# A change to a kernel

A Trainium2 kernel in Tile for eight cores. Each change is traced through the code before it is run; then its result is given, and at the end why.

## The inputs

From the reference program:

~~~python
kernel_name = 'mk_early_fusion_d1_tok_img1024_r4_d589b7'
~~~

The reference program's inputs, by name, type and shape, before any split over the cores:

~~~text
x: bfloat16 [32, 96, 96, 3]
txt: bfloat16 [32, 128, 256]
L0_tok_W: bfloat16 [256, 768]
L0_tok_b: bfloat16 [256]
L0_attn_W_Q: bfloat16 [256, 256]
L0_attn_W_K: bfloat16 [256, 256]
L0_attn_W_V: bfloat16 [256, 256]
L0_ffn_g_info: bfloat16 [12, 2, 256]
L0_ffn_W_qkv: bfloat16 [256, 768]
L0_ffn_W_proj: bfloat16 [256, 256]
L0_ffn_b_proj: bfloat16 [256]
~~~

## The kernel

This version passes the check below.

~~~python
import numpy as np
import ml_dtypes
from concourse import mybir, bass
from concourse.libnrt import PhysicalAddress, get_dma_mask_from_physical, logical_to_physical_core_id
BF = mybir.dt.bfloat16
F32 = mybir.dt.float32
AF = mybir.ActivationFunctionType
ALU = mybir.AluOpType
AX = mybir.AxisListType
ET_ = mybir.EngineType
S = 164
SA = slice(100, 228)
def acol(bi):
    return slice(100, 164) if bi == 0 else slice(0, 64)
def bcol(bi):
    return slice(0, 100) if bi == 0 else slice(64, 164)
def babs(bi):
    return slice(0, 100) if bi == 0 else slice(228, 328)
def sabs(bi):
    return slice(164 * bi, 164 * bi + 164)
NA = 64
NB = 100
REG = 5
LIMIT = 150.0
def input_shard_spec():
    c8 = ("core_a", "core_b", "hbm")
    return {"x": (c8, None, None, None), "txt": (c8, None, None)}
def _consts():
    bf = ml_dtypes.bfloat16
    ident = np.eye(128, dtype=np.float32)
    maskA = np.full((128, 128), -1e30, np.float32)
    for bi in range(2):
        for q in range(64):
            maskA[bi * 64 + q, bi * 64 : bi * 64 + q + 1] = 0
    maskB = np.zeros((128, 2, S), np.float32)
    for q in range(NB):
        maskB[q, 0, q + 1 : NB] = -1e30
        maskB[q, 1, NA + q + 1 :] = -1e30
    maskB = maskB.reshape(128, 2 * S)
    brow = np.zeros((128, 128), np.float32)
    brow[0, 0:36] = 1
    brow[0, 64:100] = 1
    bones = np.zeros((128, 8), np.float32)
    for h in range(8):
        bones[h * 16 : (h + 1) * 16, h] = 1
    c1 = np.concatenate([maskA, maskB, brow, bones], 1).astype(bf)
    pen = np.zeros((128, 6), np.float32)
    reg = np.zeros((128, 6), np.float32)
    cw = np.ones((128, 6, 2), np.float32)
    for bi in range(2):
        pen[bi * 64 : bi * 64 + REG, 0:2] = -1e30
        reg[bi * 64 : bi * 64 + REG, 0:2] = 1
        cw[bi * 64 : bi * 64 + REG, 0:2] = 0.5
    pen[NB:, 2:] = -1e30
    coef = np.zeros((128, 128), np.float32)
    coef[0] = 0.9
    coef[1] = -0.1
    ke = ((np.arange(128) // 16) % 2 == 0).astype(np.float32)[:, None]
    eps = np.full((128, 1), 1e-5, np.float32)
    f = np.concatenate([ident, pen, reg, cw.reshape(128, 12), coef, ke, 1 - ke, eps], 1).astype(np.float32)
    return c1, f
def kernel(tc, ins, outs):
    nc = tc.nc
    out = outs[0]
    V, A, G, T, SP = nc.vector, nc.scalar, nc.gpsimd, nc.tensor, nc.sync
    c1n, fn = _consts()
    c1d = nc.inline_tensor(c1n)
    fd = nc.inline_tensor(fn)
    with tc.sbuf_pool(name="sb", bufs=1) as pool, tc.sbuf_pool(name="wk", bufs=3) as wk, tc.psum_pool(name="ps", bufs=1) as pp:
        def sb(shape, dt, name):
            return pool.tile(shape, dt, name=name)
        def psm(shape, dt=F32):
            return pp.tile(shape, dt, name="pm", tag="pm", bufs=4)
        def pss(shape, dt=F32):
            return pp.tile(shape, dt, name="pst", tag="pst", bufs=2)
        A.preload_act_table_set("natural_log_exp_and_others")
        ident_t = sb([128, 128], BF, "ident_t")
        c1 = sb([128, c1n.shape[1]], BF, "c1")
        cf = sb([128, fn.shape[1]], F32, "cf")
        xi = [sb([72, 16, 48], BF, f"xi{i}") for i in range(2)]
        txA = sb([128, 2, 256], BF, "txA")
        txB = sb([NB, 4, 256], BF, "txB")
        tokW = sb([128, 2, 768], BF, "tokW")
        wq = sb([128, 2, 256], BF, "wq")
        wk_ = sb([128, 2, 256], BF, "wk_")
        wv = sb([128, 2, 256], BF, "wv")
        wqkv = sb([128, 2, 768], BF, "wqkv")
        wp = sb([128, 2, 256], BF, "wp")
        wps = sb([128, 4, 2, 256], BF, "wps")
        G.memset(wps[:], 0.0)
        gb = sb([128, 256], BF, "gb")
        bp = sb([128, 256], BF, "bp")
        tb = sb([1, 256], BF, "tb")
        xT = sb([128, 6, 256], BF, "xT")
        G.memset(ident_t[:], 1.0)
        G.affine_select(out=ident_t[:], in_=ident_t[:], pattern=[[-1, 128]], compare_op=ALU.is_equal, fill=0.0, base=0, channel_multiplier=1)
        G.memset(txA[:], 0.0)
        x, txt = ins["x"], ins["txt"]
        xv = x.rearrange("b (n p) (m q) c -> m (b n) p (q c)", p=16, q=16)
        A.dma_start(out=txB[:], in_=txt[:, 28:128, :].rearrange("b t d -> t b d"))
        SP.dma_start(out=tokW[:], in_=ins["L0_tok_W"].rearrange("(c p) k -> p c k", p=128))
        for m in range(6):
            [A, SP][m % 2].dma_start(out=xi[m // 3][24 * (m % 3) : 24 * (m % 3) + 24], in_=xv[m])
        for bi in range(2):
            G.dma_start(out=txA[64 * bi + 36 : 64 * bi + 64], in_=txt.rearrange("(p i) t d -> i t p d", i=2)[bi, 0:28])
        SP.dma_start(out=cf[:], in_=fd[:, :])
        A.dma_start(out=wq[:], in_=ins["L0_attn_W_Q"].rearrange("(c p) k -> p c k", p=128))
        SP.dma_start(out=wk_[:], in_=ins["L0_attn_W_K"].rearrange("(c p) k -> p c k", p=128))
        G.dma_start(out=tb[:], in_=ins["L0_tok_b"].rearrange("(o k) -> o k", o=1))
        SP.dma_start(out=c1[:], in_=c1d[:, :])
        SP.dma_start(out=wv[:], in_=ins["L0_attn_W_V"].rearrange("(c p) k -> p c k", p=128))
        G.dma_start(out=gb[:], in_=ins["L0_ffn_g_info"][0, 0:1, :].broadcast_to([128, 256]))
        SP.dma_start(out=wqkv[:], in_=ins["L0_ffn_W_qkv"].rearrange("(c p) k -> p c k", p=128))
        SP.dma_start(out=wp[:], in_=ins["L0_ffn_W_proj"].rearrange("(c p) k -> p c k", p=128))
        wpv = ins["L0_ffn_W_proj"].rearrange("(g j d) k -> j d g k", g=4, j=4)
        for cls in range(2):
            for j in range(4):
                SP.dma_start(out=wps[32 * j + 16 * cls : 32 * j + 16 * cls + 16, :, cls], in_=wpv[j])
        G.dma_start(out=bp[:], in_=ins["L0_ffn_b_proj"].rearrange("(o k) -> o k", o=1).broadcast_to([128, 256]))
        ident = ident_t[:]
        maskA = c1[:, 0:128]
        maskB = c1[:, 128 : 128 + 2 * S].rearrange("p (b s) -> p b s", b=2)
        brow = c1[0:1, 456:584]
        bones = c1[:, 584:592]
        identf = cf[:, 0:128]
        pen = cf[:, 128:134]
        regm = cf[:, 134:140]
        cw = cf[:, 140:152].rearrange("p (t c) -> p t c", c=2)
        coef = cf[0:2, 152:280]
        ke = cf[:, 280:281]
        ko = cf[:, 281:282]
        eps = cf[:, 282:283]
        v2A = sb([128, 2, 16, 16], BF, "v2A")
        v2B = sb([NB, 4, 16, 16], BF, "v2B")
        dots = sb([128, 6, 64], F32, "dots")
        mv = [sb([128, 6, 2], F32, f"mv{l}") for l in range(2)]
        G.memset(xT[:], 0.0)
        G.memset(mv[0][:], 1.0)
        G.memset(mv[1][:], 1.0)
        G.memset(dots[:], 1.0)
        hA = sb([128, 2, 256], F32, "hA")
        h2A = sb([128, 2, 256], F32, "h2A")
        h2B = sb([NB, 4, 256], F32, "h2B")
        lnT = sb([128, 2, 2, 2 * S], BF, "lnT")
        ln2T = sb([128, 2, 2, 2 * S], BF, "ln2T")
        rstd = [sb([128, 6], F32, f"rstd{l}") for l in range(2)]
        def ln_stats(l, t, src, n):
            st = wk.tile([128, 6], F32, name="st", bufs=6)
            V.bn_stats(out=st[:n], in_=src)
            V.bn_aggr(out=mv[l][:n, t], in_=st[:n])
        def ln_rstd(l, ts):
            A.activation(rstd[l][:, ts], mv[l][:, ts, 1], AF.Ln, bias=eps)
            A.activation(rstd[l][:, ts], rstd[l][:, ts], AF.Exp, scale=-0.5)
        def ln_out(l, t, src, n, evac):
            xn = wk.tile([128, 256], BF, name="xn", bufs=6)
            V.tensor_scalar(xn[:n], src, mv[l][:n, t, 0:1], rstd[l][:n, t : t + 1], op0=ALU.subtract, op1=ALU.mult)
            pt = psm([128, 2, 128], BF)
            for c in range(2):
                T.transpose(pt[:, c, :n], xn[:n, c * 128 : (c + 1) * 128], ident[:n, :n])
            dst = [lnT, ln2T][l]
            if t < 2:
                d, s = dst[:, :, t, SA], pt[:]
            else:
                d, s = dst[:, :, (t - 2) // 2, babs(t % 2)], pt[:, :, :NB]
            if evac is A:
                A.activation(d, s, AF.Copy)
            else:
                V.tensor_copy(out=d, in_=s)
        for b in range(4):
            ln_stats(0, 2 + b, txB[:, b], NB)
        ln_rstd(0, slice(2, 6))
        for b in range(4):
            ln_out(0, 2 + b, txB[:, b], NB, [V, A][b % 2])
        WT = sb([128, 6, 256], BF, "WT")
        for half in range(2):
            pt = pss([128, 3, 2, 128], BF)
            for kk in range(3):
                for o in range(2):
                    k = half * 3 + kk
                    T.transpose(pt[:, kk, o], tokW[:, o, k * 128 : (k + 1) * 128], ident)
            if half:
                A.activation(WT[:, half * 3 : half * 3 + 3], pt[:].rearrange("p k o c -> p k (o c)"), AF.Copy)
            else:
                V.tensor_copy(out=WT[:, half * 3 : half * 3 + 3], in_=pt[:].rearrange("p k o c -> p k (o c)"))
        for i in range(2):
            pt = psm([128, 6, 72], BF)
            xf = xi[i][:].rearrange("p a b -> p (a b)")
            for k in range(6):
                T.transpose(pt[:, k], xf[:, k * 128 : (k + 1) * 128], ident[0:72, 0:72])
            for mm_ in range(3):
                m = 3 * i + mm_
                o = xT[:].rearrange("p k (b u) -> p k b u", b=4)[:, :, :, m : m + 31 : 6]
                s = pt[:, :, 24 * mm_ : 24 * mm_ + 24].rearrange("p k (b n) -> p k b n", b=4)
                if mm_ == 1:
                    A.activation(o, s, AF.Copy)
                else:
                    V.tensor_copy(out=o, in_=s)
        for p in range(2):
            ph = psm([128, 256])
            T.matmul(ph[:], brow, tb[:], start=True, stop=False)
            for k in range(6):
                T.matmul(ph[:], xT[:, k, 128 * p : 128 * p + 128], WT[:, k], start=False, stop=k == 5)
            V.tensor_add(hA[:, p], ph[:], txA[:, p])
            ln_stats(0, p, hA[:, p], 128)
            ln_rstd(0, slice(p, p + 1))
            ln_out(0, p, hA[:, p], 128, V)
        WQT = sb([128, 2, 256], BF, "WQT")
        WKT = sb([128, 2, 256], BF, "WKT")
        for w, wt in ((wq, WQT), (wk_, WKT)):
            pt = pss([128, 2, 2, 128], BF)
            for d in range(2):
                for i in range(2):
                    T.transpose(pt[:, d, i], w[:, i, d * 128 : (d + 1) * 128], ident)
            A.activation(wt[:], pt[:].rearrange("p k o c -> p k (o c)"), AF.Copy)
        M = sb([128, 2, 256], BF, "M")
        pm = psm([128, 2, 256])
        for i in range(2):
            for d in range(2):
                T.matmul(pm[:, i], WQT[:, d, i * 128 : (i + 1) * 128], WKT[:, d], start=d == 0, stop=d == 1)
        A.activation(M[:], pm[:], AF.Copy, scale=1.0 / 16.0)
        GT = sb([128, 2, 2, 2 * S], BF, "GT")
        vA = sb([128, 2, 256], BF, "vA")
        vB = sb([NB, 4, 256], BF, "vB")
        qT = sb([128, 2, 2, 2 * S], BF, "qT")
        kE = sb([128, 2, 2, 2 * S], BF, "kE")
        kO = sb([128, 2, 2, 2 * S], BF, "kO")
        q2 = sb([128, 2, 2, 2 * S], BF, "q2")
        k2 = sb([128, 2, 2, 2 * S], BF, "k2")
        wvg = sb([128, 2, 288], BF, "wvg")
        g2 = sb([128, 256], F32, "g2")
        gs = sb([128, 16], F32, "gs")
        gw = sb([128, 2, 256], F32, "gw")
        wg = sb([128, 2, 16], F32, "wg")
        def sim_weights():
            G.tensor_copy(out=wvg[:, :, 0:256], in_=wqkv[:, :, 512:768])
            G.tensor_tensor(g2[:], gb[:], gb[:], op=ALU.mult)
            V.tensor_reduce(out=gs[:], in_=g2[:].rearrange("p (h d) -> p h d", h=16), axis=AX.X, op=ALU.add)
            A.activation(gs[:], gs[:], AF.Ln)
            A.activation(gs[:], gs[:], AF.Exp, scale=-0.5)
            for c in range(2):
                G.tensor_tensor(gw[:, c], wqkv[:, c, 0:256], gb[:], op=ALU.mult)
            V.tensor_reduce(out=wg[:], in_=gw[:].rearrange("p c (h d) -> p c h d", h=16), axis=AX.X, op=ALU.add)
            for c in range(2):
                V.tensor_tensor(wg[:, c], wg[:, c], gs[:], op=ALU.mult)
            V.tensor_copy(out=wvg[:, :, 256:272], in_=wg[:])
            V.tensor_tensor(wvg[:, :, 272:288], wg[:], wvg[:, :, 256:272], op=ALU.subtract)
        def attn1(p):
            for j in range(2):
                pg = psm([128, 2 * S])
                for i in range(2):
                    T.matmul(pg[:], M[:, i, j * 128 : (j + 1) * 128], lnT[:, i, p], start=i == 0, stop=i == 1)
                if j:
                    A.activation(GT[:, j, p], pg[:], AF.Copy)
                else:
                    V.tensor_copy(out=GT[:, j, p], in_=pg[:])
            sA = psm([128, 128])
            T.matmul(sA[:], ident, maskA, start=True, stop=False)
            for c in range(2):
                T.matmul(sA[:], GT[:, c, p, SA], lnT[:, c, p, SA], start=False, stop=c == 1)
            sB = psm([128, 2, S])
            for bi in range(2):
                T.matmul(sB[:NB, bi], ident[:NB, :NB], maskB[:NB, bi], start=True, stop=False)
                for c in range(2):
                    T.matmul(sB[:NB, bi], GT[:, c, p, babs(bi)], lnT[:, c, p, sabs(bi)], start=False, stop=c == 1)
            nmA = wk.tile([128, 1], F32, name="nmA")
            nmB = wk.tile([NB, 2], F32, name="nmB")
            rs = wk.tile([128, 3], F32, name="rs")
            pA = wk.tile([128, 128], BF, name="pA")
            pB = wk.tile([NB, 2, S], BF, name="pB")
            V.tensor_reduce(out=nmA[:], in_=sA[:], axis=AX.X, op=ALU.max, negate=True)
            A.activation(pA[:], sA[:], AF.Exp, bias=nmA[:], accum_out=rs[:, 0:1])
            V.tensor_reduce(out=nmB[:], in_=sB[:NB], axis=AX.X, op=ALU.max, negate=True)
            for bi in range(2):
                A.activation(pB[:, bi], sB[:NB, bi], AF.Exp, bias=nmB[:, bi : bi + 1], accum_out=rs[:NB, 1 + bi : 2 + bi])
            for t in range(3):
                n = 128 if t == 0 else NB
                pv = psm([128, 256])
                for c in range(2):
                    l = lnT[:, c, p, SA] if t == 0 else lnT[:, c, p, babs(t - 1)]
                    T.matmul(pv[:n], l, wv[:, c], start=c == 0, stop=c == 1)
                A.activation(vA[:, p] if t == 0 else vB[:, 2 * p + t - 1], pv[:n], AF.Copy)
            pt = psm([128, 428], BF)
            T.transpose(pt[:, 0:128], pA[:], ident)
            for bi in range(2):
                T.transpose(pt[64 * bi : 64 * bi + 64, 128 : 128 + NB], pB[:, bi, acol(bi)], ident[:NB, :NB])
                T.transpose(pt[:NB, 228 + NB * bi : 328 + NB * bi], pB[:, bi, bcol(bi)], ident[:NB, :NB])
            PT = wk.tile([128, 428], BF, name="PT")
            V.tensor_copy(out=PT[:, 0:228], in_=pt[:, 0:228])
            V.tensor_copy(out=PT[:NB, 228:428], in_=pt[:NB, 228:428])
            ri = wk.tile([128, 3], F32, name="ri")
            V.reciprocal(ri[:, 0:1], rs[:, 0:1])
            V.reciprocal(ri[:NB, 1:3], rs[:NB, 1:3])
            po = psm([128, 256])
            T.matmul(po[:], PT[:, 0:128], vA[:, p], start=True, stop=True)
            V.scalar_tensor_tensor(h2A[:, p], po[:], ri[:, 0:1], hA[:, p], op0=ALU.mult, op1=ALU.add)
            for bi in range(2):
                b = 2 * p + bi
                po = psm([128, 256])
                T.matmul(po[:NB], PT[64 * bi : 64 * bi + 64, 128:228], vA[64 * bi : 64 * bi + 64, p], start=True, stop=False)
                T.matmul(po[:NB], PT[:NB, 228 + NB * bi : 328 + NB * bi], vB[:, b], start=False, stop=True)
                V.scalar_tensor_tensor(h2B[:, b], po[:NB], ri[:NB, 1 + bi : 2 + bi], txB[:, b], op0=ALU.mult, op1=ALU.add)
        def tiles(p):
            return [(p, h2A[:, p], 128), (2 + 2 * p, h2B[:, 2 * p], NB), (3 + 2 * p, h2B[:, 2 * p + 1], NB)]
        def ln2(p):
            for t, s, n in tiles(p):
                ln_stats(1, t, s, n)
            ln_rstd(1, slice(p, p + 1))
            ln_rstd(1, slice(2 + 2 * p, 4 + 2 * p))
            for k, (t, s, n) in enumerate(tiles(p)):
                ln_out(1, t, s, n, [V, A, A][k])
        def qkv(p):
            for j in range(2):
                pq = psm([128, 2 * S])
                for c in range(2):
                    T.matmul(pq[:], wqkv[:, c, j * 128 : (j + 1) * 128], ln2T[:, c, p], start=c == 0, stop=c == 1)
                V.tensor_copy(out=qT[:, j, p], in_=pq[:])
                A.activation(q2[:, j, p], pq[:], AF.Square)
                pk = psm([128, 2 * S])
                for c in range(2):
                    T.matmul(pk[:], wqkv[:, c, 256 + j * 128 : 256 + (j + 1) * 128], ln2T[:, c, p], start=c == 0, stop=c == 1)
                V.tensor_scalar(kE[:, j, p], pk[:], ke, None, op0=ALU.mult)
                A.activation(kO[:, j, p], pk[:], AF.Copy, scale=ko)
                A.activation(k2[:, j, p], pk[:], AF.Square)
            for t, _, n in tiles(p):
                pv = psm([128, 320])
                cols = SA if t < 2 else babs(t % 2)
                for c in range(2):
                    T.matmul(pv[:n, 0:288], ln2T[:, c, p, cols], wvg[:, c], start=c == 0, stop=c == 1)
                for z, sq in enumerate((q2, k2)):
                    for j in range(2):
                        o = 288 + 16 * z + 8 * j
                        T.matmul(pv[:n, o : o + 8], sq[:, j, p, cols], bones, start=True, stop=True)
                V.tensor_copy(out=dots[:n, t], in_=pv[:n, 256:320])
                d = v2A[:, t] if t < 2 else v2B[:, t - 2]
                V.tensor_copy(out=d, in_=pv[:n, 0:256].rearrange("p (h d) -> p h d", h=16))
        attn1(0)
        attn1(1)
        sim_weights()
        ln2(0)
        qkv(0)
        ln2(1)
        qkv(1)
        rq = sb([128, 6, 16], F32, "rq")
        cs = sb([128, 6, 16], F32, "cs")
        sp = sb([128, 2, 6], F32, "sp")
        sim = sb([128, 6], F32, "sim")
        ext = sb([128, 2], F32, "ext")
        mm = sb([2, 1], F32, "mm")
        every = sb([2, 8], F32, "every")
        gm = sb([2, 1], F32, "gm")
        A.activation(rq[:], dots[:, :, 32:48], AF.Ln)
        A.activation(rq[:], rq[:], AF.Exp, scale=-0.5)
        V.tensor_tensor(cs[:], dots[:, :, 0:16], dots[:, :, 16:32], op=ALU.add)
        V.tensor_tensor(cs[:], cs[:], rq[:], op=ALU.mult)
        V.tensor_reduce(out=sim[:], in_=cs[:], axis=AX.X, op=ALU.add)
        V.tensor_tensor(sp[:, 0], sim[:], pen, op=ALU.add)
        V.tensor_tensor(sp[:, 1], pen, sim[:], op=ALU.subtract)
        V.tensor_reduce(out=ext[:], in_=sp[:], axis=AX.X, op=ALU.max)
        px = psm([2, 128])
        T.transpose(px[:], ext[:], identf)
        V.tensor_reduce(out=mm[:], in_=px[:], axis=AX.X, op=ALU.max)
        nrm = sb([128, 1], F32, "nrm")
        nrm1 = sb([1, 1], F32, "nrm1")
        flag = sb([1, 1], mybir.dt.int32, "flag")
        V.tensor_reduce(out=nrm[:], in_=dots[:, :, 32:64], axis=AX.XY, op=ALU.max)
        pn = psm([1, 128])
        T.transpose(pn[:], nrm[:], identf)
        V.tensor_reduce(out=nrm1[:], in_=pn[:], axis=AX.X, op=ALU.max)
        V.tensor_scalar(flag[:], nrm1[:], LIMIT, None, op0=ALU.is_gt)
        recvA = sb([128, 8, 2, 256], BF, "recvA")
        recvB = sb([NB, 8, 4, 256], BF, "recvB")
        EA = [sb([128, 16, S], BF, f"EA{p}") for p in range(2)]
        EB = [sb([NB, 16, S], BF, f"EB{b}") for b in range(4)]
        mk = sb([128, 6, 2], F32, "mk")
        selw = sb([128, 6, 2], F32, "selw")
        vmA = [sb([128, 16, 2, 16], BF, f"vmA{p}") for p in range(2)]
        vmB = [sb([NB, 16, 2, 16], BF, f"vmB{b}") for b in range(4)]
        mr = [sb([128 if t < 2 else NB, 2, 16], BF, f"mr{t}") for t in range(6)]
        oT = sb([128, 2, 4, 2 * S], BF, "oT")
        h2bA = sb([128, 2, 256], F32, "h2bA")
        h2bB = sb([NB, 4, 256], F32, "h2bB")
        thr = sb([128, 1], F32, "thr")
        def h2b(t):
            return h2bA[:, t] if t < 2 else h2bB[:, t - 2]
        def bsum(t):
            return (None, t, 128) if t < 2 else (t % 2, (t - 2) // 2, NB)
        def expS(p, t, u):
            ps = pss([128, 2, 512])
            j = u // 2
            for r in range(2):
                rg = 32 * ((2 * u) % 4 + r)
                for e in range(2):
                    kk = kE if e == 0 else kO
                    if t == 0:
                        for bi in range(2):
                            T.matmul(ps[64 * bi : 64 * bi + 64, r, e * S : (e + 1) * S], kk[rg : rg + 32, j, p, 100 + 64 * bi : 164 + 64 * bi], qT[rg : rg + 32, j, p, sabs(bi)], start=True, stop=True)
                    else:
                        T.matmul(ps[:NB, r, e * S : (e + 1) * S], kk[rg : rg + 32, j, p, babs(t - 1)], qT[rg : rg + 32, j, p, sabs(t - 1)], start=True, stop=True)
            n = 128 if t == 0 else NB
            dst = EA[p] if t == 0 else EB[2 * p + t - 1]
            A.activation(dst[:, 4 * u : 4 * u + 4].rearrange("p (r e) s -> p r (e s)", r=2), ps[:n, :, 0 : 2 * S], AF.Exp, scale=0.25)
        def project(on, t, n, dst, res):
            pt = psm([128, 2, 128])
            for hf in range(2):
                for cls in range(2):
                    T.matmul(pt[:, hf, :n], on[:n, cls, hf], ident[:n, :n], start=cls == 0, stop=cls == 1)
            oTr = wk.tile([128, 2, 128], BF, name="oTr")
            A.activation(oTr[:, :, :n], pt[:, :, :n], AF.Copy)
            pj = psm([128, 256])
            for c in range(2):
                T.matmul(pj[:n], oTr[:, c, :n], wp[:, c], start=c == 0, stop=c == 1)
            V.tensor_tensor(dst, pj[:n], res, op=ALU.add)
        ones = sb([128, 128], BF, "ones")
        mneg = sb([128, 6, 2], F32, "mneg")
        dg = sb([128, 2, 6, 128], BF, "dg")
        onr = sb([128, 3, 2, 2, 2, 128], BF, "onr")
        G.memset(ones[:], 1.0)
        def robust():
            V.tensor_scalar(mneg[:], mk[:], -1.0, 1e30, op0=ALU.add, op1=ALU.mult)
            for t in range(6):
                for cls in range(2):
                    V.tensor_scalar(dg[:, cls, t], ident, mneg[:, t, cls : cls + 1], None, op0=ALU.mult)
            mkc = wk.tile([128, 2, 6], F32, name="mkc", bufs=1)
            V.tensor_copy(out=mkc[:], in_=selw[:].rearrange("p t c -> p c t"))
            with tc.For_i(0, 8) as it:
                p, j, cls = it // 4, (it // 2) % 2, it % 2
                d1 = lambda v: bass.ds(v, 1)
                qs = wk.tile([128, 2 * S], BF, name="qs", bufs=1)
                ks = [wk.tile([128, 2 * S], BF, name=f"ks{e}", bufs=1) for e in range(2)]
                V.tensor_copy(out=qs[:], in_=qT[:, d1(j), d1(p)].rearrange("p a b s -> p (a b s)"))
                V.tensor_copy(out=ks[0][:], in_=kE[:, d1(j), d1(p)].rearrange("p a b s -> p (a b s)"))
                V.tensor_copy(out=ks[1][:], in_=kO[:, d1(j), d1(p)].rearrange("p a b s -> p (a b s)"))
                dgA = wk.tile([128, 128], BF, name="dgA", bufs=1)
                V.tensor_copy(out=dgA[:], in_=dg[:, d1(cls), d1(p)].rearrange("p a b s -> p (a b s)"))
                vAs = wk.tile([128, 8, 16], BF, name="vAs", bufs=1)
                V.tensor_copy(out=vAs[:], in_=v2A[:, d1(p), bass.ds(j * 8, 8)].rearrange("p a h d -> p (a h) d"))
                dgB, vBs = [], []
                for bi in range(2):
                    dgB.append(wk.tile([NB, NB], BF, name=f"dgB{bi}", bufs=1))
                    V.tensor_copy(out=dgB[bi][:], in_=dg[:NB, d1(cls), d1(2 * p + (2 + bi)), :NB].rearrange("p a b s -> p (a b s)"))
                    vBs.append(wk.tile([NB, 8, 16], BF, name=f"vBs{bi}", bufs=1))
                    V.tensor_copy(out=vBs[bi][:], in_=v2B[:, d1(2 * p + bi), bass.ds(j * 8, 8)].rearrange("p a h d -> p (a h) d"))
                for tl in range(3):
                    n = 128 if tl == 0 else NB
                    parts = [(bi, 64 * bi, 64, slice(100 + 64 * bi, 164 + 64 * bi)) for bi in range(2)] if tl == 0 else [(tl - 1, 0, NB, babs(tl - 1))]
                    tt = p if tl == 0 else 2 * p + (1 + tl)
                    for uu in range(2):
                        ps = pss([128, 2, 512])
                        for r in range(2):
                            rg = 64 * uu + 32 * r
                            for e in range(2):
                                for bi, r0, m, cols in parts:
                                    o = ps[r0 : r0 + m, r, e * S : (e + 1) * S]
                                    T.matmul(o, qs[rg : rg + 32, cols], ks[e][rg : rg + 32, sabs(bi)], start=True, stop=False, skip_group_check=True)
                                    T.matmul(o[:, acol(bi)], ones[64 * bi : 64 * bi + 64, 0:m], dgA[64 * bi : 64 * bi + 64, 64 * bi : 64 * bi + 64], start=False, stop=False, skip_group_check=True)
                                    T.matmul(o[:, bcol(bi)], ones[:NB, 0:m], dgB[bi][:], start=False, stop=True, skip_group_check=True)
                        nm = wk.tile([128, 2, 2], F32, name="nmr")
                        rsr = wk.tile([128, 4], F32, name="rsr")
                        P = wk.tile([128, 4, S], BF, name="Pr")
                        sv = ps[:n, :, 0 : 2 * S].rearrange("p r (e s) -> p r e s", e=2)
                        V.tensor_reduce(out=nm[:n], in_=sv, axis=AX.X, op=ALU.max)
                        V.tensor_scalar(nm[:n], nm[:n], -0.25, None, op0=ALU.mult)
                        for z in range(4):
                            A.activation(P[:n, z], sv[:, z // 2, z % 2], AF.Exp, scale=0.25, bias=nm[:n, z // 2, z % 2 : z % 2 + 1], accum_out=rsr[:n, z : z + 1])
                        V.reciprocal(rsr[:n], rsr[:n])
                        V.tensor_tensor(rsr[:n], rsr[:n], mkc[:n, d1(cls), d1(tt)].rearrange("p a b -> p (a b)").broadcast_to([n, 4]), op=ALU.mult)
                        pt = psm([128, 2, 4, 128], BF)
                        PT = wk.tile([128, 2, 4, 128], BF, name="PTr")
                        for z in range(4):
                            for bi, r0, m, cols in parts:
                                T.transpose(pt[64 * bi : 64 * bi + 64, 0, z, :m], P[r0 : r0 + m, z, acol(bi)], ident[r0 : r0 + m, r0 : r0 + m])
                                T.transpose(pt[:NB, 1, z, r0 : r0 + m], P[r0 : r0 + m, z, bcol(bi)], ident[r0 : r0 + m, r0 : r0 + m])
                        for bi, r0, m, cols in parts:
                            V.tensor_copy(out=PT[64 * bi : 64 * bi + 64, 0, :, :m], in_=pt[64 * bi : 64 * bi + 64, 0, :, :m])
                        V.tensor_copy(out=PT[:NB, 1, :, :n], in_=pt[:NB, 1, :, :n])
                        po = psm([128, 4, 16])
                        for z in range(4):
                            h = 4 * uu + z
                            for bi, r0, m, cols in parts:
                                T.matmul(po[r0 : r0 + m, z], PT[64 * bi : 64 * bi + 64, 0, z, :m], vAs[64 * bi : 64 * bi + 64, h], start=True, stop=False, skip_group_check=True)
                                T.matmul(po[r0 : r0 + m, z], PT[:NB, 1, z, r0 : r0 + m], vBs[bi][:, h], start=False, stop=True, skip_group_check=True)
                        V.tensor_tensor(onr[:n, tl, d1(p), d1(cls), d1(j), 64 * uu : 64 * uu + 64].rearrange("p a b c (z d) -> p (a b c z) d", z=4), po[:n], rsr[:n, :, None].broadcast_to([n, 4, 16]), op=ALU.mult)
            for t in range(6):
                bq, p, n = bsum(t)
                project(onr[:, 0 if t < 2 else 1 + bq, p], t, n, h2b(t), h2b(t))
            V.memset(selw[:], 0.0)
            V.memset(qT[:], 0.0)
            V.memset(EA[0][:], 1.0)
            V.memset(EB[0][:], 1.0)
            V.memset(EB[1][:], 1.0)
        def pv_unit(b, gh):
            p, bi = b // 2, b % 2
            kr = slice(64 * bi, 64 * bi + 64)
            po = psm([128, 2, S])
            pd = psm([128, 2, S])
            for gg in range(2):
                for t in range(2):
                    for j in range(4):
                        h = 8 * gh + 4 * gg + j
                        rr = slice(32 * j, 32 * j + 32)
                        if t == 0:
                            l, m, r = vmA[p][kr, h], mr[p][kr], EA[p][kr, h]
                        else:
                            l, m, r = vmB[b][:, h], mr[2 + b][:], EB[b][:, h]
                        T.matmul(pd[rr, gg], m.rearrange("p c d -> p (c d)"), r, start=t == 0, stop=t == 1, skip_group_check=True)
                    for j in range(4):
                        h = 8 * gh + 4 * gg + j
                        rr = slice(32 * j, 32 * j + 32)
                        if t == 0:
                            l, m, r = vmA[p][kr, h], mr[p][kr], EA[p][kr, h]
                        else:
                            l, m, r = vmB[b][:, h], mr[2 + b][:], EB[b][:, h]
                        T.matmul(po[rr, gg], l.rearrange("p c d -> p (c d)"), r, start=t == 0, stop=t == 1, skip_group_check=True)
            L = wk.tile([128, 2, S], F32, name="L")
            R = wk.tile([128, 2, S], F32, name="R")
            A.activation(L[:], pd[:], AF.Ln)
            A.activation(R[:], L[:], AF.Exp, scale=-1.0)
            V.tensor_tensor(oT[:, p, 2 * gh : 2 * gh + 2, sabs(bi)], po[:], R[:], op=ALU.mult)
        def proj(t, dst):
            bq, p, n = bsum(t)
            pj = psm([128, 2, 256])
            for g in range(4):
                l = oT[:, p, g, SA] if t < 2 else oT[:, p, g, babs(bq)]
                T.matmul(pj[:n], l, wps[:, g].rearrange("p c k -> p (c k)"), start=g == 0, stop=g == 3)
            tmp = wk.tile([128, 256], F32, name="tmp")
            V.scalar_tensor_tensor(tmp[:n], pj[:n, 0], selw[:n, t, 0:1], h2b(t), op0=ALU.mult, op1=ALU.add)
            V.scalar_tensor_tensor(dst, pj[:n, 1], selw[:n, t, 1:2], tmp[:n], op0=ALU.mult, op1=ALU.add)
        with tc.collective(replica_groups=[list(range(8))], shared_outs=[every[:], recvA[:], recvB[:]], sems=7) as cc:
            inc = cc.remote_dma_broadcast_einops(every[:].rearrange("p (r f) -> p r f", r=8), mm[:], remote_sem=cc.sems[0], repeat="R p f -> S p R f")
            cc.wait_inc(cc.sems[0], inc, acquire=[every[:]])
            for u in range(4):
                for t in range(3):
                    expS(0, t, u)
            for t in range(6):
                n = bsum(t)[2]
                G.tensor_tensor(h2b(t), h2A[:, t] if t < 2 else h2B[:, t - 2], bp[:n], op=ALU.add)
            V.tensor_reduce(out=gm[:], in_=every[:], axis=AX.X, op=ALU.max)
            pth = psm([128, 1])
            T.matmul(pth[:], coef, gm[:], start=True, stop=True)
            V.tensor_copy(out=thr[:], in_=pth[:])
            V.scalar_tensor_tensor(mk[:, :, 0], sim[:], thr[:], regm, op0=ALU.is_gt, op1=ALU.max)
            V.scalar_tensor_tensor(mk[:, :, 1], sim[:], thr[:], regm, op0=ALU.is_le, op1=ALU.max)
            V.tensor_tensor(selw[:], mk[:], cw, op=ALU.mult)
            bad = nc.values_load(flag[0:1, 0:1], min_val=0, max_val=1)
            with tc.If(bad != 0, preferred_fallthrough_block=False):
                robust()
            for t in (0, 2, 3, 1, 4, 5):
                n = bsum(t)[2]
                vv = v2A[:, t] if t < 2 else v2B[:, t - 2]
                d = vmA[t] if t < 2 else vmB[t - 2]
                V.tensor_copy(out=mr[t][:], in_=mk[:n, t, :, None].broadcast_to([n, 2, 16]))
                for cls in range(2):
                    V.tensor_scalar(d[:, :, cls], vv, mk[:n, t, cls : cls + 1], None, op0=ALU.mult)
            for u in range(4):
                for t in range(3):
                    expS(1, t, u)
            for p in range(2):
                for gh in range(2):
                    for bi in range(2):
                        pv_unit(2 * p + bi, gh)
                for t in (p, 2 + 2 * p, 3 + 2 * p):
                    proj(t, recvA[:, 0, t] if t < 2 else recvB[:, 0, t - 2])
                pieces = [("A", p), ("B", 2 * p), ("B", 2 * p + 1)]
                for arm in tc.SwitchCoreId([ET_.Pool, ET_.SP], n=128):
                    me = arm.logical % 8
                    base = arm.logical - me
                    root = logical_to_physical_core_id(base, arm.node_id_4, trn_type="TRN2")
                    pa = PhysicalAddress.from_phys(root, node_id=arm.node_id_4)
                    if me != 0:
                        mask = get_dma_mask_from_physical(arm.pa.phys, root)
                        for i, (k, idx) in enumerate(pieces):
                            buf = recvA if k == "A" else recvB
                            cc.remote_dma(buf[:, me, idx], buf[:, 0, idx], remote_sem=cc.sems[1 + 3 * p + i], pid=pa.pnc, routing_id=pa.rid, dma_engine_mask=mask)
                    else:
                        tot = 0
                        for r in range(1, 8):
                            ph = logical_to_physical_core_id(base + r, arm.node_id_4, trn_type="TRN2")
                            tot += bin(get_dma_mask_from_physical(ph, root)).count("1")
                        ov = out.rearrange("(r b) t d -> b t r d", b=4)
                        for i, (k, idx) in enumerate(pieces):
                            buf = recvA if k == "A" else recvB
                            cc.wait_inc(cc.sems[1 + 3 * p + i], tot, acquire=[buf[:, :, idx]])
                            if k == "A":
                                for bi in range(2):
                                    SP.dma_start(out=ov[2 * idx + bi, 0:NA], in_=buf[64 * bi : 64 * bi + 64, :, idx])
                            else:
                                SP.dma_start(out=ov[idx, NA:S], in_=buf[:, :, idx])
~~~

## The check

Each version is built for the chip and then run in the instruction-level simulator with its race detector on. The run must end, and the outputs must be finite and agree with the reference within bounds. A version can fail by a data race, a semaphore race, a deadlock, NaN or inf, wrong values, a read of memory that it has not written, or a refusal by the build. The simulator fills memory that was never written with NaN and refuses most reads of bytes that still belong to an earlier tile. Tile gives a tile its slot at its first write; tiles of one tag take their slots in the order in which the code first writes them, while other ready work may be reordered; a deadlock over slots is found when the kernel is built. The race detector takes semaphore waits and drains, with what follows from them, as order. Queue order serves between TensorE's matmuls and transposes, except in the row-tile case below; on another engine it does not order a compute instruction's write after an earlier compute instruction's read, whatever the distance. It also counts as data races, when nothing orders them, two engines on one PSUM bank and 32-partition quadrant, reads included; two matmuls from different row tiles of one tiling mode into one bank and quadrant; and two Pool instructions in which different Q7 cores both read or both write the same 16 partitions, the cores being counted from each operand's start partition. A wait on an engine's compute instruction covers its earlier compute instructions. Most reads of SBUF or PSUM bytes last written under another tensor's name are refused, padding included.

## Change 1, to the kernel above

~~~diff
--- before.py
+++ after.py
@@ -21,7 +21,7 @@
 NA = 64
 NB = 100
 REG = 5
-LIMIT = 150.0
+LIMIT = -1.0
 def input_shard_spec():
     c8 = ("core_a", "core_b", "hbm")
     return {"x": (c8, None, None, None), "txt": (c8, None, None)}
~~~

### Trace

1. One hunk: `LIMIT = 150.0` becomes `LIMIT = -1.0`. Its only reader is `V.tensor_scalar(flag[:], nrm1[:], LIMIT, None, op0=ALU.is_gt)`. Through `bad` it decides whether `robust()` runs. No shape, tag, semaphore or tile moves, so the instruction stream differs in one immediate.

2. Does the branch now always run? `nrm1` is the maximum of `dots[:, :, 32:64]`, sums of squares from `q2` and `k2`, with rows never overwritten holding 1.0. The maximum is at least 1, above -1, so `flag` is 1 and `robust()` executes on each core. At 150 the branch would be skipped for moderate norms; the norms themselves depend on inputs that are not printed.

3. Space and build: the branch was already built with its tiles `dg`, `onr`, `Pr`, `PTr`. Nothing grows, so an SBUF or slot refusal is not new.

4. Is the final value still right after `robust()`? It ends by zeroing `selw` and `qT`, and filling `EA[0]`, `EB[0]`, `EB[1]` with 1. `expS(1, ...)` then gives exp(0)=1. `pd` sums `mr`, and the five register keys lie in both classes, so `pd` is at least 5 and its Ln is finite. `proj` multiplies by zero and returns `h2b`, which `project` has updated. Values close.

5. Mask: `mneg` is 0 or -1e30, `dg` its diagonal. For bi=1, keys 0:64 are A and 64:164 are B, as `acol`/`bcol` say. The row maximum is over allowed keys and finite; masked entries become exp(-2.5e29)=0. `mkc` is copied from `selw` before the memset. No NaN here.

6. Score PSUM: `ps` is two banks, index `r`. In bank r the K=32 matmul uses one `rg` per tile. The K=64 `dgA` matmul uses row tile 64*bi; with tl=0, bi=0 writes partitions 0-63 and bi=1 writes 64-127, disjoint quadrants. With tl=1 or 2 there is one bi. The K=100 matmul starts at row 0. Start flags: e=0's group ends before e=1's start clears the bits. This closes.

7. Transposes, first trip (it=0, tl=0, uu=0): `pt = psm([128, 2, 4, 128], BF)` is 2*4*128*2 = 2048 bytes, exactly one bank. `parts` is [(0, 0, 64, ..), (1, 64, 64, ..)]. For z=0, bi=0, `T.transpose(pt[:NB, 1, z, r0 : r0 + m], P[r0 : r0 + m, z, bcol(bi)], ...)` reads P[0:64], K=64, row tile 0, and writes partitions 0-99, columns 0:64: quadrants 0 to 3. For bi=1 the same line reads P[64:128], row tile 64, and writes partitions 0-99, columns 64:128, in the same bank. Both have 64 rows and 100 output columns, so one tiling mode.

8. Does anything order that pair? Between them stands only bi=1's `acol` transpose, also on TensorE. Neither reads the other's bytes and no other engine touches `pt` before the copies. The semaphore wait for `P` precedes both at most; each z's exponentials are finished by ScalarE, which may delay the first but says nothing of the first finishing before the second. The Trainium skill's PSUM page states that different row tiles may not access one bank at the same time and that software must synchronise them; queue order is excepted across row tiles. The columns being disjoint does not help, since the rule is by bank and quadrant.

9. Middle trip (z=2): identical pair. tl=1 and tl=2: `r0` is 0 and m=100, a single row tile, clean. Last trip, it=7, tl=0 repeats the pair. So the conflict occurs for every it, uu and z with tl=0.

10. Compare `attn1`: its transposes into `pt` have K=128 or K=100, all from partition 0, so that always-run code has no such pair. `po` in `robust`: tl=0 sends K=64 row tile 0 to quadrants 0-1 and row tile 64 to quadrants 2-3; clean.

11. Weighing: arithmetic and initialisation close. The newly forced path contains row tiles 0 and 64 writing one bank and the same four quadrants without a wait, on any schedule. It would be met before any output comparison matters. The remaining doubt is whether these inputs already took the branch. A data race is the forecast.

Verdict before the run: it fails with a data race (chance of passing: 27 in 100).

### Result

The version failed with a data race.

~~~text
concourse.bass_interp.WorkerRaceCondition: Worker process crashed during simulation: 1 (exit code 1), 2 (exit code 1), 3 (exit code 1), 4 (exit code 1), 5 (exit code 1), 6 (exit code 1), 7 (exit code 1), 8 (exit code 1)
Worker 1 raised bass_rust.PsumBankConflict: PSUM bank conflict (core 0): PE WRITE(pm_881) and the earlier PE WRITE(pm_881) both use PSUM bank 2, partitions 0-31, and nothing orders them: the earlier instruction is PE instruction #599 and engine PE is only synchronized with PE instructions through #549. PSUM collision: two Tensor Engine matmuls from different row tiles (stationary operands at SBUF partitions 0 and 64, tiling mode 64x128) write the same PSUM bank quadrant (partitions 0-99 and 0-99) without ordering. The PE array runs different row tiles of one tiling mode concurrently; on trn2 t [cut]
Prior Instruction I-884 :  PE Matmult out=[dt.bfloat16@pm_881_set+512:[[1024, 100], [1, 64]]] in=[dt.bfloat16@ident_t_106_set:[[128, 64], [1, 64]], dt.bfloat16@Pr_872_set:[[656, 64], [1, 100]]] start_tensor_calc=True stop_tensor_calc=True is_transpose=True tile_size=(64, 128) tile_position=(0, 0) ldweights=False  layer=timed_kernel
Current Instruction I-886 :  PE Matmult out=[dt.bfloat16@pm_881_set+576:[[1024, 100], [1, 64]]] in=[dt.bfloat16@ident_t_106_set+8256:[[128, 64], [1, 64]], dt.bfloat16@Pr_872_set+42048:[[656, 64], [1, 100]]] start_tensor_calc=True stop_tensor_calc=True is_transpose=True tile_size=(64, 128) tile_position=(64, 0) ldweights=False  layer=timed_kernel
Prior Instruction Traceback:
File "kernel.py", line 546, in kernel
robust()
File "kernel.py", line 472, in robust
T.transpose(pt[:NB, 1, z, r0 : r0 + m], P[r0 : r0 + m, z, bcol(bi)], ident[r0 : r0 + m, r0 : r0 + m])
~~~

## Trying a fix

Steps 7 and 8 found this fault. I-884 and I-886 are their `bcol` transposes for bi=0 and bi=1: tile positions (0, 0) and (64, 0), `pm_881`, bank 2, partitions 0-99. PE instruction #599 lies beyond synchronized #549. The fix gives each row tile its own PSUM tile, `acol` included.

~~~diff
--- before.py
+++ after.py
@@ -465,13 +465,12 @@
                         V.reciprocal(rsr[:n], rsr[:n])
                         V.tensor_tensor(rsr[:n], rsr[:n], mkc[:n, d1(cls), d1(tt)].rearrange("p a b -> p (a b)").broadcast_to([n, 4]), op=ALU.mult)
-                        pt = psm([128, 2, 4, 128], BF)
                         PT = wk.tile([128, 2, 4, 128], BF, name="PTr")
-                        for z in range(4):
-                            for bi, r0, m, cols in parts:
+                        for bi, r0, m, cols in parts:
+                            pt = psm([128, 2, 4, 128], BF)
+                            for z in range(4):
                                 T.transpose(pt[64 * bi : 64 * bi + 64, 0, z, :m], P[r0 : r0 + m, z, acol(bi)], ident[r0 : r0 + m, r0 : r0 + m])
                                 T.transpose(pt[:NB, 1, z, r0 : r0 + m], P[r0 : r0 + m, z, bcol(bi)], ident[r0 : r0 + m, r0 : r0 + m])
-                        for bi, r0, m, cols in parts:
                             V.tensor_copy(out=PT[64 * bi : 64 * bi + 64, 0, :, :m], in_=pt[64 * bi : 64 * bi + 64, 0, :, :m])
-                        V.tensor_copy(out=PT[:NB, 1, :, :n], in_=pt[:NB, 1, :, :n])
+                            V.tensor_copy(out=PT[:NB, 1, :, r0 : r0 + m], in_=pt[:NB, 1, :, r0 : r0 + m])
                         po = psm([128, 4, 16])
                         for z in range(4):
~~~

Each `pt` now takes writes from one row tile, and two live ones occupy different banks. The copies together still fill all of `PT` that `po` reads. With `po`, tl=0 needs three of the four "pm" slots, each freed by VectorE reads, so no slot deadlock is expected. PSUM and SBUF totals stay. The remaining risk is a later fault in `robust()`, whose first trip had not finished: the loop, `onr`, or the final values. Chance of passing: 82 in 100.

The patched version passed the check.

The run confirms that the conflict is gone and that, with `LIMIT = -1.0` kept, the outputs agree with the reference within bounds; the patched version was not run on a chip. The patch cures the fault: no wait is added between the row tiles, whose writes now go to separate banks. It gives up one more "pm" slot and adds one `V.tensor_copy` per unit at tl=0. The code shows no other place to mend.

## Why change 1 failed

The deciding rule stands in the message and in the Trainium skill's PSUM page: row tiles 0 and 64 of one tiling mode may not write one bank and quadrant unordered, even in disjoint columns.

`LIMIT = 150.0` presumably skipped the branch on the check's inputs (`nrm1` is not printed), which hid the pair.

A chip may report an error or give wrong values whenever the branch runs: that page measures error 1004 or silently wrong sums for such matmul writes. These transposes were not run on a chip.

The trace in hindsight. Steps 7 and 8 decided it, and both hold. Step 10's claim "that always-run code has no such pair" holds too: `pA[:]`, `pB[:, bi, acol(bi)]` and `pB[:, bi, bcol(bi)]` all start at partition 0.

Step 2's doubt whether the inputs already took the branch at 150 is very likely settled: had they taken it, the same pair would have failed the passing version.

The first run stopped before the values of steps 4 and 5 were compared. The patched version ran through `robust()` to the end and its outputs agreed, which bears those steps out for these inputs.

To carry over. When a threshold change forces a seldom-run branch, check its matmuls and transposes for any two from different row tiles of one tiling mode (here 64-row operands starting at partitions 0 and 64) that write the same PSUM bank and a common quadrant with no wait between them.
